# A change to a kernel

A Trainium2 kernel in raw Bass. Each change is traced through the code before it is run; then its result is given, and at the end why.

## The inputs

From the reference program:

~~~python
kernel_name = 'mk_adaln_attn_ffn_d2_seqx_r8_929da6'
~~~

The reference program's inputs, by name, type and shape:

~~~text
x: float32 [4, 256, 256]
fside_BxSxS_0: float32 [4, 256, 256]
cond_512: float32 [4, 64]
L0_cond_w: float32 [256]
L0_cond_u: float32 [256]
L0_attn_w_qkv: float32 [256, 768]
L0_attn_w_o: float32 [256, 256]
L0_attn_dw1: float32 [256, 1, 4, 128]
L0_attn_qkw: float32 [1, 4, 128, 4, 16]
L0_attn_dd_w: float32 [256, 1, 64]
L0_cond2_w: float32 [256]
L0_cond2_u: float32 [256]
L0_ffn_router_w: float32 [16, 256]
L0_ffn_w_gate: float32 [16, 256, 176]
L0_ffn_w_up: float32 [16, 256, 176]
L0_ffn_w_down: float32 [16, 176, 256]
L0_ffn_sh_gate: float32 [256, 704]
L0_ffn_sh_up: float32 [256, 704]
L0_ffn_sh_down: float32 [704, 256]
L0_ffn_sh_gate_w: float32 [256, 1]
L1_cond_w: float32 [256]
L1_cond_u: float32 [256]
L1_attn_wq: float32 [256, 256]
L1_attn_wk: float32 [256, 64]
L1_attn_wv: float32 [256, 64]
L1_attn_wo: float32 [256, 256]
L1_cond2_w: float32 [256]
L1_cond2_u: float32 [256]
L1_ffn_W1: float32 [8, 256, 512]
L1_ffn_b1: float32 [8, 512]
L1_ffn_W2: float32 [8, 512, 512]
L1_ffn_b2: float32 [8, 512]
L1_ffn_W3: float32 [8, 512, 256]
L1_ffn_b3: float32 [8, 256]
L1_ffn_Wg: float32 [256, 8]
L1_ffn_bg: float32 [8]
~~~

## The kernel

This version passes the check below. Parts that the changes do not touch are left out, as marked.

~~~python
from contextlib import ExitStack
import concourse.bass as bass
from concourse import mybir
import numpy as np
F32 = mybir.dt.float32
BF16 = mybir.dt.bfloat16
F16 = mybir.dt.float16
U32 = mybir.dt.uint32
ALU = mybir.AluOpType
ACT = mybir.ActivationFunctionType
X = mybir.AxisListType.X
P = 128
# ... lines 13 to 17 left out
N0, HD0 = 16, 16
# ... lines 19 to 62 left out
PROJ0, EVA0, EVD0, TAIL0, TAILD0 = 21, 18, 7, 6, 4
# ... lines 64 to 67 left out
class Steps:
    def __init__(self, eng, own):
        self.eng, self.own, self.n = eng, own, 0
        self.last = None
    def __call__(self, ins):
        ins.then_inc(self.own, 1)
        self.n += 1
        self.last = (self.own, self.n)
# ... lines 76 to 83 left out
def build(nc, d, out, slots0, made0, slots, split1, made1):
    ctx = ExitStack()
    with ctx:
# ... lines 87 to 138 left out
        rankq, rankkT = cut(2, 384), cut(2, 384)
# ... lines 140 to 203 left out
        before, begin = cut1(2, E1 + 1), cut1(2, E1 + 1)
# ... lines 205 to 220 left out
        ps = ctx.enter_context(nc.psum_tensor("ps", [P, 8, BANK], F32))
# ... lines 222 to 227 left out
        projected, evac_a, evac_d = sem("projected"), sem("evacuated_act"), sem("evacuated_dve")
# ... lines 229 to 488 left out
            st(pool.memset(vals1, 0.0))
            st.settle()
            for buf in range(2):
                pool.memset(kst[:, buf, :, :, 24:25], 1.0)
                ins = pool.memset(vals1[:, buf, :, :, 8:9], 1.0)
            ins.then_inc(pads_ready, 1)
            pool.wait_ge(slots_blank, 16 * (E1 + 2))
            for stage, taus in enumerate((range(HEAD), range(HEAD, HEAD + TT), range(HEAD + TT, TAU))):
                pool.wait_ge(slots_ready, stage + 1)
                for tau in taus:
                    for k in range(2):
                        pool.indirect_dma_start(slots[:], bass.IndirectOffsetOnAxis(ap=slot_ids[:, k, tau:tau + 1], axis=0),
                                                rows_out[:, tau], None).then_inc(scattered, 16)
            for j in range(TILES):
                pool.wait_ge(w_picked, j + 1)
                for half in range(SIZES[j]):
                    pool.wait_ge(y1_read, UNIT0[j] + half + 1)
                    ids = idslot[:, 2 * (j % 4) + half:2 * (j % 4) + half + 1]
                    pool.indirect_dma_start(made1[:], bass.IndirectOffsetOnAxis(ap=ids, axis=0), ytok[:, j % MADE, half], None,
                                            bounds_check=2 * NT - 1, oob_is_err=False).then_inc(made_out[j % MADE], 16)
            for n in range(MADE):
                pool.wait_ge(made_out[n], stored1(TILES - MADE + n))
        @block.scalar
        def _(act):
            st = Steps(act, act_own)
            act.wait_ge(ld["cond"], 16 * 2)
            st(act.activation(small[:, 16:24], wu[:, 0].rearrange("p i c -> p (i c)"), ACT.Exp))
            st.settle()
            act.activation(small[:, 24:32], small[:, 16:24], ACT.Exp, scale=-1.0).then_inc(c_act, 1)
            act.wait_ge(c_dve, 1)
            act.activation(small[:, 4:8], small[:, 0:4], ACT.Tanh, scale=0.5).then_inc(c_act, 1)
            act.wait_ge(c_dve, 2)
            act.activation(ek[:, :, 0:T], ek[:, :, 0:T], ACT.Exp).then_inc(c_act, 1)
            def exp_slice(n):
                act.wait_ge(euk_in, n + 1)
                act.activation(euk[:], euk[:], ACT.Exp).then_inc(euk_out, 1)
            exp_slice(0)
            def sigmoid_batch(b):
                if b:
                    act.wait_ge(xc_ready, b)
                act.activation(sig[:], xT[:, :, bass.ds(b * T, T)], ACT.Tanh, scale=0.5).then_inc(sig_ready, 1)
            act.wait_ge(ld["x"], 48)
            def outputs_turned(b):
                act.wait_ge(tail_pe, b * TAIL0 + 5)
                act.activation(oT.rearrange("p a t -> p (a t)"), ps[:, 2], ACT.Copy).then_inc(tail_act, 1)
            sigmoid_batch(0)
            act.wait_ge(c_dve, 8)
            act.activation(ek[:, :, T:], ek[:, :, T:], ACT.Exp).then_inc(c_act, 1)
            def hidden_out(b):
                for h in range(2):
                    act.wait_ge(projected, b * PROJ0 + 1 + h)
                    act.activation(hid[:, 2 * h:2 * h + 2].rearrange("p c t -> p (c t)"), ps[:, hidden_bank(h)],
                                   ACT.Gelu_apprx_tanh).then_inc(evac_a, 1)
            hidden_out(0)
            for b in range(B):
                for tt in range(TT):
                    if b and tt:
                        outputs_turned(b - 1)
                    act.wait_ge(projected, b * PROJ0 + 5 + 2 * tt)
                    act.activation(v0[:, tt], ps[:, value_bank(tt), 0:C], ACT.Copy).then_inc(evac_a, 1)
                    act.activation(dd[:, tt], ps[:, value_bank(tt), C:C + 64], ACT.Tanh).then_inc(evac_a, 1)
                    act.wait_ge(evac_d, b * EVD0 + 1 + 2 * tt)
                    q, k = (qk[:, tt, n].rearrange("p (n h) -> p n h", h=HD0) for n in range(2))
                    act.activation(qs[:, tt, :, 1], q, ACT.Copy)
                    act.activation(ks[:, tt, :, 0], k, ACT.Copy).then_inc(evac_a, 1)
                if b == 0:
                    sigmoid_batch(1)
                for u in TURNED_ACT:
                    act.wait_ge(projected, b * PROJ0 + 8 + u)
                    act.activation(turned(u), turned_bank(u), ACT.Copy).then_inc(evac_a, 1)
                def diagonals_pre(n):
                    if n >= 4:
                        act.wait_ge(s_ready, b * N0 + n - 3)
                    for tt in range(TT):
                        for i in range(2):
                            ins = act.activation(diag_pre[:, n % 4, 2 * tt + i], ident[:], ACT.Copy,
                                                 scale=mixw[:, tt, 1, 2 + i, n:n + 1])
                    ins.then_inc(dg_pre, 1)
                act.wait_ge(mix_ready, b + 1)
                for n in range(3):
# ... lines 569 to 576 stand in the diff
                    if n >= 2:
                        act.wait_ge(r_ready, b * N0 + n - 1)
                    if n >= 3:
                        act.wait_ge(h_done, b * N0 + n - 2)
                        act.wait_ge(t_ready, b * N0 + n - 2)
                    act.activation(prob[:, n % 3, 0:P], logit[:, s, 0:P], ACT.Exp, bias=nmax[:, s, 0:1], scale=-1.0,
                                   accum_out=rsum[:, s, 0:1])
                    act.activation(prob[:, n % 3, P:], logit[:, s, P:], ACT.Exp, bias=nmax[:, s, 1:2], scale=-1.0,
                                   accum_out=rsum[:, s, 1:2]).then_inc(p_exp, 1)
                def second_rank(n):
                    if n >= 2:
                        act.wait_ge(lmax, b * N0 + n - 1)
                    for tt, cols in enumerate((slice(0, P), slice(P, 384))):
                        ins = act.activation(second[:, n % 2, cols], rankq[:, 1, cols], ACT.Copy,
                                             scale=mixw[:, tt, 0, 3, n:n + 1])
                    ins.then_inc(second_ready, 1)
                def normalise(n):
                    act.wait_ge(r_ready, b * N0 + n + 1)
                    for tt, cols in enumerate((slice(0, P), slice(P, 384))):
                        ins = act.activation(prob[:, n % 3, cols], prob[:, n % 3, cols], ACT.Copy,
                                             scale=rinv[:, n % 2, tt:tt + 1])
                    ins.then_inc(p_norm, 1)
                def turn_out(n):
                    act.wait_ge(t_ready, b * N0 + n + 1)
                    if n >= 2:
                        act.wait_ge(pv_done, b * N0 + n - 1)
                    act.activation(probT[:, n % 2], ps[:, 2 + n % 2, 0:384], ACT.Copy).then_inc(t_read, 1)
# ... lines 604 to 609 stand in the diff
                        turn_out(2 * p - 2)
                        turn_out(2 * p - 1)
                    if 2 * p + 3 < N0:
                        diagonals_pre(2 * p + 3)
# ... lines 614 to 624 stand in the diff
                    if p == 1:
                        exp_slice(2 * b + 1)
                exp_slice(2 * b + 2)
                if 0 < b < B - 1:
                    hidden_out(b + 1)
                act.wait_ge(pv_done, b * N0 + N0)
                act.activation(owT.rearrange("p (a g) t -> p a (g t)", a=2), ps[:, 4:6], ACT.Copy).then_inc(tail_act, 1)
                if b + 2 < B:
                    sigmoid_batch(b + 2)
                if b == 0:
                    hidden_out(1)
            def gate0(cols, done):
                act.wait_ge(x_done, done)
                act.activation(hT[:, :, cols], xT[:, :, cols], ACT.Tanh, scale=0.5).then_inc(route_act, 1)
            gate0(slice(0, DONE0), B - 1)
            outputs_turned(B - 1)
            gate0(slice(DONE0, NT), B)
            act.wait_ge(route_dve, 2)
            act.activation(pr0, pr0, ACT.Exp).then_inc(route_act, 1)
            act.activation(sg0, lg0[:, :, E0], ACT.Tanh, scale=0.5).then_inc(route_act, 1)
            for q in range(TAU // 2):
                act.wait_ge(turned0, q + 1)
                act.activation(rows0[:, 0, 2 * q:2 * q + 2, 0:C], ps[:, 2 + q].rearrange("p (a c) -> p a c", c=C),
                               ACT.Copy).then_inc(rows0_ready, 1)
            for q in range(TAU // 2):
                act.activation(rows0[:, 1, 2 * q:2 * q + 2, 0:C], ps[:, 2 + q].rearrange("p (a c) -> p a c", c=C),
                               ACT.Copy).then_inc(rows0_ready, 1)
            act.wait_ge(euk_in, EARLY)
            act.activation(fac[:, 2, :, T:], fac[:, 2, :, T:], ACT.Exp)
            act.activation(fac[:, 3], fac[:, 3], ACT.Exp).then_inc(euk_out, 1)
            for u in range(SHUNITS):
                act.wait_ge(shgu_pe, u + 1)
                if u >= 2:
                    act.wait_ge(shmid_done, u - 1)
                rows = min(P, SH0 - u // 2 * P)
                act.activation(shact[0:rows, u % 2], ps[0:rows, shared_banks(u)], ACT.Silu).then_inc(sh_silu, 1)
            act.wait_ge(route_dve, 3)
            def shared_out(q):
                act.wait_ge(shdown_pe, 2 * q + 2)
                for half in range(2):
                    tau = 2 * q + half
                    ins = act.activation(sum0[:, tau], ps[:, shared_down_bank(tau), half * C:(half + 1) * C], ACT.Copy,
                                         scale=sg0[:, tau:tau + 1])
                ins.then_inc(sum0_done, 1)
            for q in range(SHD_EARLY // 2):
                shared_out(q)
            def tile_out0(j):
                act.wait_ge(XT0_pe, j + 1)
                act.activation(XT0[:, j % 2].rearrange("p k n -> p (k n)"), ps[:, j % 2, 0:C], ACT.Copy)\
                    .then_inc(XT0_ready, 1)
            def gated(j):
                act.wait_ge(gu0_pe, j + 1)
                if j >= 2:
                    act.wait_ge(mid0_done, j - 1)
                act.activation(act0[:, j % 2], ps[:, 2 + j % 2, 0:I0], ACT.Silu).then_inc(silu0, 1)
            def mid_out(j):
                act.wait_ge(midT0_pe, j + 1)
                if j >= 2:
                    act.wait_ge(down0_pe, j - 1)
                act.activation(midT0[0:HALF0, j % 2].rearrange("p k n -> p (k n)"), ps[0:HALF0, 4 + j % 2, 0:2 * P],
                               ACT.Copy).then_inc(midT0_ready, 1)
            tile_out0(0)
            tile_out0(1)
            gated(0)
            for j in range(TILES0):
                if j + 2 < TILES0:
                    tile_out0(j + 2)
                if j + 1 < TILES0:
                    gated(j + 1)
                mid_out(j)
            for q in range(SHD_EARLY // 2, TAU // 2):
                shared_out(q)
            def sigmoid1(b):
                cols = slice(b * T, (b + 1) * T)
                act.wait_ge(x0_done, b + 1)
                act.activation(hT[:, :, cols], xT[:, :, cols], ACT.Tanh, scale=0.5).then_inc(sig1_ready, 1)
            def exps1(i, k):
                u = 6 * i + k
                act.wait_ge(st1_pe, u + 1)
                if u >= 4:
                    act.wait_ge(pv1_pe, u - 3)
                act.activation(probT1[:, u % 4], ps[:, 2:4], ACT.Exp, scale=HD1 ** -0.5).then_inc(exp1_done, 1)
            def stacks_out(b, half):
                act.wait_ge(turn1_pe, 2 * b + half + 1)
                act.activation(kT1[:, b % 2, half], ps[:, 7].bitcast(F16)[:, 0:T], ACT.Copy)
                act.activation(qT1[:, b % 2, half].rearrange("p r t -> p (r t)"), ps[:, 6].bitcast(F16),
                               ACT.Copy).then_inc(turn1_read, 1)
            def maxed_out(i):
                act.wait_ge(turn2_pe, i + 1)
                act.activation(qT2[:, i % 2].rearrange("p r t -> p (r t)"), ps[:, 0].bitcast(F16),
                               ACT.Copy).then_inc(turn2_read, 1)
            def outputs_out(i):
                act.wait_ge(pv1_pe, 6 * i + 6)
                act.activation(oraw[:, i % 2], ps[:, 4:6], ACT.Copy).then_inc(oraw_read, 1)
            def o1T_out(b):
                act.wait_ge(fin1_pe, b + 1)
                act.activation(o1T[:, b % 2].rearrange("p a t -> p (a t)"), ps[:, 6], ACT.Copy).then_inc(fin1_read, 1)
# ... lines 722 to 727 left out
            def high_rows(q):
                act.wait_ge(turned_h, q + 1)
                high = rows_out.bitcast(F16)[:, 2 * q:2 * q + 2, 0:C]
                act.activation(high, ps[:, rows_bank(q)].rearrange("p (a c) -> p a c", c=C), ACT.Copy).then_inc(high_ready, 1)
            def high_chunk(n, q):
# ... lines 733 to 737 left out
                act.activation(piece_parts[:, n % 2, 0, cols], piece[:, n % 2, cols], ACT.Copy).then_inc(piece_high, 1)
# ... lines 739 to 774 left out
            for q in range(TAU // 2):
                act.wait_ge(base_pe, q + 1)
                act.activation(base[:, 2 * q:2 * q + 2].rearrange("p a c -> p (a c)"), ps[:, 2 + q], ACT.Copy)\
                    .then_inc(base_ready, 1)
            def tile_out(j):
                act.wait_ge(XT_pe, j + 1)
                n = SIZES[j] * P
                act.activation(XT[:, j % 2].rearrange("p a k n -> p (a k) n")[:, :, 0:n],
                               ps[:, 6].bitcast(F16).rearrange("p (b n) -> p b n", n=SLOTS)[:, :, 0:n], ACT.Copy)\
# ... lines 784 to 791 left out
            def rows_weighed(j):
# ... lines 793 to 795 left out
                for half in range(SIZES[j]):
                    u = UNIT0[j] + half
                    act.wait_ge(y1_ready, u + 1)
                    act.activation(ytok[:, j % MADE, half], ps[:, 4 + u % 2, 0:C], ACT.Copy,
# ... lines 800 to 813 left out
        def _(dve):
# ... lines 815 to 834 left out
            def slice_steps(n, nth, early=False, first=False):
# ... lines 836 to 855 left out
                def early_own_term():
# ... lines 857 to 860 left out
                    done["own"] = st.last
                def early_sums():
                    dve.wait_ge(*done["own"])
# ... lines 864 to 884 left out
                    if q == 0:
                        dve.wait_ge(*done["floor"])
                    part = den[:, q // 2, (q % 2) * P:(q % 2 + 1) * P]
                    st(dve.reciprocal(part, part))
                    done["invert"] = st.last
                def finish():
                    dve.wait_ge(*done["invert"])
                    st(dve.scalar_tensor_tensor(
                        fac[:, bass.ds(i, 1), :, cols].rearrange("p i c t -> p (i c) t"), num[:],
                        oscale[:, bass.ds(b, 1)], den[:], ALU.mult, ALU.mult))
                    st.settle()
                def finish_first(c):
                    if c == 0:
                        dve.wait_ge(sums_out, nth + 1)
                    dve.wait_ge(*done["invert"])
                    st(dve.scalar_tensor_tensor(fac[:, 0, c, cols], num[:, c], oscale[:, 0:1], den[:, c],
                                                ALU.mult, ALU.mult))
                    st.settle()
                    if c == 0:
                        dve.wait_ge(sig_ready, 1)
                    ins = dve.scalar_tensor_tensor(xc[:, c], sig[:, c], 1.0, fac[:, 0, c, cols], ALU.add, ALU.mult)
                    if c == 0:
                        cs(ins)
                    else:
                        st.tell(ins, xc_ready, 1)
                if first:
                    return [lambda: forward(num, ekv), lambda: backward(backn, ekv), own_term, lambda: forward(den, ek),
                            lambda: backward(backd, ek), first_sums, floor, lambda: invert(0), lambda: invert(1),
                            lambda: finish_first(0), lambda: invert(2), lambda: invert(3), lambda: finish_first(1)]
                return [*([] if early else [shifted]), lambda: forward(num, ekv), lambda: forward(den, ek),
                        lambda: backward(backn, ekv), lambda: backward(backd, ek),
                        *([early_own_term, early_sums] if early else [own_term]), floor, *(lambda q=q: invert(q) for q in range(4)), finish]
            for step in slice_steps(0, 0, first=True):
                step()
            def condition_batch(b, which, count):
                dve.wait_ge(sig_ready, count)
                st.tell(dve.scalar_tensor_tensor(xc[:], sig[:], 1.0, fac[:, which, :, bass.ds(b * T, T)], ALU.add, ALU.mult),
                        xc_ready, count)
            dve.wait_ge(ld["x"], 48)
            cs(dve.tensor_scalar(ek[:, :, T:], kT[:, :, T:], 30.0, None, ALU.min))
            dve.wait_ge(c_act, 4)
            st(dve.tensor_tensor(ekv[:, :, T:], ek[:, :, T:], kT[:, :, T:], ALU.mult))
            split = []
            def residual_first(b):
                dve.wait_ge(tail_pe, b * TAIL0 + 6)
                here = xT[:, :, b * T:(b + 1) * T]
                st.tell(dve.tensor_tensor(here, here, ps[:, 4].rearrange("p (m t) -> p m t", m=CT), ALU.add),
                        x_done, b + 1)
            def condition_rows(which, cols, act_done, done):
                dve.wait_ge(route_act, act_done)
                st.tell(dve.scalar_tensor_tensor(hT[:, :, cols], hT[:, :, cols], 1.0, fac[:, which, :, cols], ALU.add, ALU.mult),
                        h_ready, done)
            own_terms = [(i, c, cols) for i, cols in ((2, slice(T, NT)), (3, slice(0, NT))) for c in range(CT)]
            def own_term_bounded(n):
                i, c, cols = own_terms[n]
                return dve.tensor_scalar(fac[:, i, c, cols], kT[:, c, cols], wu[:, 1, i, c:c + 1], 30.0, ALU.add, ALU.min)
            st(dve.memset(vs[:, :, :, 1], 0.0))
            for b in range(B):
                def scaled_qk(tt, event):
                    dve.wait_ge(projected, b * PROJ0 + 3 + 3 * tt)
                    st(dve.tensor_scalar(qk[:, tt, 0], ps[:, qk_bank(tt), 0:C], HD0 ** -0.5, None, ALU.mult))
                    st.tell(dve.tensor_copy(qk[:, tt, 1], ps[:, qk_bank(tt), C:]), evac_d, b * EVD0 + event)
                def heads(ap):
                    return ap.rearrange("p (n h) -> p n h", h=HD0)
                def stack_heads(tt):
                    q, k = heads(qk[:, tt, 0]), heads(qk[:, tt, 1])
                    dve.wait_ge(evac_a, b * EVA0 + 4 + 3 * tt)
                    st(dve.scalar_tensor_tensor(qs[:, tt, :, 0], spread(dd[:, tt, 0:16], 2, HD0), 1.0, q,
                                                ALU.add, ALU.mult))
                    st.tell(dve.tensor_tensor(ks[:, tt, :, 1], k, spread(dd[:, tt, 16:32], 2, HD0), ALU.mult),
                            stacked, b * 4 + tt + 1)
                scaled_qk(0, 1)
                st.settle()
                stack_heads(0)
                dve.wait_ge(projected, b * PROJ0 + 4)
                flat = mixw.rearrange("p t c i m -> p (t c) i m")
                st.tell(dve.tensor_copy(mixw.rearrange("p t c i m -> p (t c i m)"), ps[:, 6]), evac_d, b * EVD0 + 2)
                st.settle()
                st(dve.tensor_tensor(sq, flat[:, :, 0:2], flat[:, :, 0:2], ALU.mult))
                st.settle()
# ... lines 965 to 971 stand in the diff
                stack_heads(1)
                if b:
                    residual_first(b - 1)
                for tt in range(TT):
                    q, k = heads(qk[:, tt, 0]), heads(qk[:, tt, 1])
                    st(dve.tensor_tensor(qw[:, tt].rearrange("p i (n h) -> p i n h", h=HD0), spread(q, 1, 2),
                                         spread(mixw[:, tt, 0, 0:2], 3, HD0), ALU.mult))
                    st.tell(dve.tensor_tensor(kw[:, tt].rearrange("p i (n h) -> p i n h", h=HD0), spread(k, 1, 2),
                                              spread(mixw[:, tt, 1, 0:2], 3, HD0), ALU.mult),
                            stacked, b * 4 + tt + 3)
                dve.wait_ge(norm_out, b + 1)
                st.tell(dve.tensor_tensor(flat[:, :, 2:4], flat[:, :, 2:4], spread(ms, 3, N0), ALU.mult),
                        mix_ready, b + 1)
                for at, u in enumerate(TURNED_DVE):
                    dve.wait_ge(projected, b * PROJ0 + 8 + u)
                    st.tell(dve.tensor_copy(turned(u), turned_bank(u)), evac_d, b * EVD0 + 4 + at)
                for tt in range(TT):
                    ins = dve.tensor_copy(vs[:, tt, :, 0], heads(v0[:, tt]))
                    if tt:
                        st.tell(ins, values_ready, b + 1)
                    else:
                        st(ins)
                dve.wait_ge(mix_ready, b + 1)
                for i, part in enumerate((fold, fold_tmp)):
                    st(dve.tensor_tensor(part, spread(mixw[:, :, 3, i], 3, N0), spread(mixw[:, :, 3, 2 + i], 2, N0), ALU.mult))
                dve.wait_ge(projected, b * PROJ0 + 18)
# ... lines 998 to 1005 stand in the diff
                def fold_values(n):
                    if n >= 4:
                        dve.wait_ge(pv_done, b * N0 + n - 3)
# ... lines 1009 to 1016 stand in the diff
                    s = n % 2
                    dve.wait_ge(s_ready, b * N0 + n + 1)
                    dve.wait_ge(second_ready, b * N0 + n + 1)
                    if n >= 2:
                        dve.wait_ge(p_exp, b * N0 + n - 1)
                    for tt in range(TT):
                        ins = dve.scalar_tensor_tensor(logit[:, s, tiles[tt]], rankq[:, 0, tiles[tt]],
                                                       mixw[:, tt, 0, 2, n:n + 1], ps[:, s, tiles[tt]],
                                                       ALU.mult, ALU.add)
                    st.tell(ins, s_read, b * N0 + n + 1)
                def maximum(n):
                    s = n % 2
                    for tt in range(TT):
                        ins = dve.tensor_tensor_reduce(logit[:, s, tiles[tt]], logit[:, s, tiles[tt]],
                                                       second[:, s, tiles[tt]], -1.0, 3.0e38, ALU.add, ALU.min,
                                                       nmax[:, s, tt:tt + 1])
                    st.tell(ins, lmax, b * N0 + n + 1)
                def mix(n):
                    dve.wait_ge(p_norm, b * N0 + n + 1)
                    if n % 2 or n == N0 - 2:
                        dve.wait_ge(h_done, b * N0 + n)
                    for i in range(2):
                        for tt in range(TT):
                            w = mixw[:, tt, 2, i, n:n + 1]
                            dst = mixq[:, i, tiles[tt]]
                            if n == 0:
                                ins = dve.tensor_scalar(dst, prob[:, n % 3, tiles[tt]], w, None, ALU.mult)
                            else:
                                ins = dve.scalar_tensor_tensor(dst, prob[:, n % 3, tiles[tt]], w, dst, ALU.mult, ALU.add)
                    st.tell(ins, h_done, b * N0 + n + 1)
                def invert(n):
# ... lines 1048 to 1055 stand in the diff
                        if p:
                            fold_values(2 * p)
                        dve.wait_ge(s_read, b * N0 + 2 * p + 1)
                        first_rank(2 * p + 1)
                        maximum(2 * p)
                        dve.wait_ge(s_read, b * N0 + 2 * p + 2)
                    if p == N0 // 2 and b == 0:
                        for step in own[9:12]:
                            step()
                        condition_batch(1, 0, 2)
                    if p:
                        mix(2 * p - 2)
                    else:
                        fold_values(0)
                    if p < N0 // 2:
                        maximum(2 * p + 1)
                        invert(2 * p)
                    if p:
                        mix(2 * p - 1)
                    else:
                        fold_values(1)
                    if p < N0 // 2:
                        invert(2 * p + 1)
                    if 0 < p < N0 // 2:
                        fold_values(2 * p + 1)
                    for step in extra.get(p, []):
# ... lines 1082 to 1088 stand in the diff
                    dve.wait_ge(tail_pe, b * TAIL0 + 1 + i)
                    st.tell(dve.tensor_copy(mixqT[:, i], ps[:, 2 + i, 0:384]), tail_dve, b * TAILD0 + 1 + i)
                for step in late_own[1:] + following[1:2]:
                    step()
                dve.wait_ge(tail_pe, b * TAIL0 + 3)
                for tt in range(TT):
                    turned_own = ps[:, 4 + tt].rearrange("p (n e h) -> p e n h", e=2, h=HD0)[:, 0]
                    st(dve.scalar_tensor_tensor(heads(o_tok[:, tt]), spread(dd[:, tt, 32:48], 2, HD0), 1.0, turned_own,
                                                ALU.add, ALU.mult))
# ... lines 1098 to 1105 stand in the diff
                                         ps[:, 2:4, i * C:(i + 1) * C].rearrange("p t (n h) -> p t n h", h=HD0),
                                         spread(mixw[:, :, 2, 2 + i], 3, HD0), ALU.mult))
                st.settle()
                st(dve.tensor_tensor(o_tok, o_tok, o_tmp[:, 0], ALU.add))
                st.settle()
                st.tell(dve.tensor_tensor(o_tok, o_tok, o_tmp[:, 1], ALU.add), tail_dve, b * TAILD0 + 4)
# ... lines 1112 to 1118 stand in the diff
            residual_first(B - 1)
            own_term_bounded(2)
            def below_maximum(lg, pr, mx, told):
                n = pr.shape[2]
                st(dve.tensor_reduce(mx, lg[:, :, 0:n], X, ALU.max))
                st.settle()
                st.tell(dve.tensor_tensor(pr, lg[:, :, 0:n], spread(mx, 2, n), ALU.subtract), route_dve, told)
            def shares(pr, mx, act_done):
                dve.wait_ge(route_act, act_done)
                st(dve.tensor_reduce(mx, pr, X, ALU.add))
                st.settle()
                st(dve.reciprocal(mx, mx))
                st.settle()
                st(dve.tensor_tensor(pr, pr, spread(mx, 2, pr.shape[2]), ALU.mult))
                st.settle()
            def choose(pr, top, idf, taus):
                for tau in taus:
                    st(dve.max(top[:, tau], pr[:, tau]))
                st.settle()
                for tau in taus:
                    st(dve.max_index(idx0[:, tau], top[:, tau], pr[:, tau]))
                st.settle()
                part = slice(taus.start, taus.stop)
                st(dve.tensor_copy(idf[:, part], idx0[:, part]))
                st.settle()
            condition_rows(1, slice(DONE0, NT), 2, 2)
            st.tell(own_term_bounded(3), euk_in, EARLY)
            dve.wait_ge(ld["moe0"], 8 * 16)
            st(dve.memset(sums0[:, 0], 0.0))
            st(dve.memset(ones16, 1.0))
            dve.wait_ge(route_pe, 2)
            st.tell(dve.tensor_copy(lg0, ps[:, 0].rearrange("p (a n) -> p a n", n=64)[:, :, 0:E0 + 1]), route_dve, 1)
            st.settle()
            below_maximum(lg0, pr0, mx0, 2)
            shares(pr0, mx0, 3)
            dve.wait_ge(route_act, 4)
            st.tell(dve.tensor_scalar(sg0, sg0, 0.5, 0.5, ALU.mult, ALU.add), route_dve, 3)
            choose(pr0, top0, idf0, range(TAU))
            st(dve.tensor_reduce(mx0, top0[:, :, 0:K0], X, ALU.add))
            st.settle()
            st(dve.tensor_scalar(mx0, mx0, 1e-9, None, ALU.max))
            st.settle()
            st(dve.reciprocal(mx0, mx0))
            st.settle()
            st(dve.tensor_tensor(top0, top0, spread(mx0, 2, 8), ALU.mult))
            st.settle()
            def mark(k):
                st(dve.tensor_copy(rows0.bitcast(U32)[:, k % 2, :, C], ids0[:, k]))
                return dve.tensor_copy(rows0[:, k % 2, :, C + 1], top0[:, :, k])
            for k in range(K0):
                st(dve.tensor_tensor(oh0[:, k], spread(iota[:], 1, TAU), spread(idf0[:, :, k], 2, E0), ALU.is_equal))
            st.settle()
            st(dve.tensor_reduce(sel0.rearrange("p a e -> p (a e)"), oh0.rearrange("p k a e -> p (a e) k"), X, ALU.add))
            st.settle()
            for tau in range(TAU):
                st(dve.tensor_tensor(sums0[:, tau + 1], sums0[:, tau], sel0[:, tau], ALU.add))
                st.settle()
            dve.sem_inc(sel0_ready, 1)
            dve.wait_ge(ranks0_pe, 1)
            ranks = ps[:, 1, 0:TAU * E0].rearrange("p (a e) -> p a e", e=E0)
            st(dve.tensor_tensor(place0, ranks, spread(iota_rows0[:, 0:E0], 1, TAU), ALU.add))
            st.settle()
            for k in range(K0):
                st(dve.tensor_tensor(placed0[:, k], oh0[:, k], place0, ALU.mult))
            for k in range(2):
                st(mark(k))
            st.settle()
            st(dve.tensor_reduce(slotf0.rearrange("p k a -> p (k a)"), placed0.rearrange("p k a e -> p (k a) e"), X,
                                 ALU.add))
            st.settle()
            st.tell(dve.tensor_copy(slot_ids0, slotf0.rearrange("p k a -> p (k a)")), slots0_ready, 1)
            def shared_mid(u):
                m, half = divmod(u, 2)
                rows = min(P, SH0 - m * P)
                dve.wait_ge(sh_silu, u + 1)
                dve.tensor_tensor(shmid[0:rows, m, half * 512:(half + 1) * 512], ps[0:rows, shared_banks(u, 1)],
                                  shact[0:rows, u % 2], ALU.mult).then_inc(shmid_done, 1)
            shared_mid(0)
            count = ps[:, 1, TAU * E0:(TAU + 1) * E0]
            st(dve.tensor_tensor(begun0, spread(count, 2, TAU), spread(full_units0[:], 1, E0), ALU.is_ge))
# ... lines 1199 to 1236 left out
            for u in range(2, SHUNITS):
                shared_mid(u)
                if u >= 6:
                    split[u]()
# ... lines 1241 to 1257 left out
            late = [step for n in range(FIRST_LATE, 4 * B) for step in slice_steps(n, n, early=True)]
            middle(0)
            for j in range(TILES0):
# ... lines 1261 to 1264 left out
                for step in late[j * len(late) // TILES0:(j + 1) * len(late) // TILES0]:
                    step()
# ... lines 1267 to 1333 left out
            def normalise(i):
                b, half = divmod(i, 2)
                dve.wait_ge(oturn_pe, i + 1)
                sums = ps[:, 6:8].rearrange("p t (x c) -> p (t x) c", c=32)[:, :, 8]
                rin = rinv1[:, i % 2]
                st(dve.reciprocal(rin, sums))
                st.settle()
                for tt in range(TT):
                    o = ps[:, 6 + tt].rearrange("p (r g c) -> p r g c", g=4, c=32)[:, :, :, 0:HD1]
                    scale = rin[:, tt * 16:(tt + 1) * 16].rearrange("p (r g) -> p r g", g=4)
                    dst = otok1[:, b % 2, tt, half * P:(half + 1) * P].rearrange("p (g r d) -> p r g d", r=REP, d=HD1)
                    ins = dve.tensor_tensor(dst, o, spread(scale, 3, HD1), ALU.mult)
                    if tt:
                        st.tell(ins, onorm_done, i + 1)
                    else:
                        st(ins)
# ... lines 1350 to 1431 left out
            for i in range(2 * B):
                b, half = divmod(i, 2)
                for k in range(6):
# ... lines 1435 to 1444 left out
                    if i and k == (2 if i == 2 * B - 1 else 0):
                        normalise(i - 1)
# ... lines 1447 to 1470 left out
            normalise(2 * B - 1)
# ... lines 1472 to 1559 left out
        def _(pe):
# ... lines 1561 to 1564 left out
            def hidden_first():
                for k in range(CT):
# ... lines 1567 to 1570 left out
                    for c in range(4):
                        ins = mm(ps[:, hidden_bank(c // 2), (c % 2) * T:(c % 2 + 1) * T], dw1[:, k, c * P:(c + 1) * P],
                                 xc[:, k], k + c % 2 == 0, k == CT - 1, True)
                        if k and c % 2:
                            ins.then_inc(projected, 1)
            def hidden0(b, h):
# ... lines 1577 to 1583 left out
                ins.then_inc(projected, 1)
            def queries_keys(b, tt):
                for k in range(CT):
                    ins = mm(ps[:, qk_bank(tt)], xc[:, k, tt * P:(tt + 1) * P], wqkv[:, k, 0:2 * C], k == 0, k == CT - 1)
                ins.then_inc(projected, 1)
            def values_gates(b, tt):
# ... lines 1590 to 1592 left out
                ins.then_inc(projected, 1)
            def mixing0(b):
                pe.wait_ge(evac_a, b * EVA0 + 2)
# ... lines 1596 to 1601 left out
                ins.then_inc(projected, 1)
# ... lines 1603 to 1608 left out
            for b in range(B):
                for u in range(10):
# ... lines 1611 to 1613 left out
                    if u in (0, 3):
                        pe.wait_ge(evac_a, b * EVA0 + 5 + u)
                    if u == 8:
                        pe.wait_ge(evac_a, b * EVA0 + 12)
# ... lines 1618 to 1622 left out
                    ins.then_inc(projected, 1)
# ... lines 1624 to 1635 left out
                pe.wait_ge(evac_a, b * EVA0 + 13)
                scores(0)
                pe.wait_ge(evac_a, b * EVA0 + 16)
                for i in range(2):
# ... lines 1640 to 1643 left out
                    ins.then_inc(projected, 1)
                pe.wait_ge(evac_d, b * EVD0 + 5)
                for i in range(2):
# ... lines 1647 to 1650 left out
                    ins.then_inc(projected, 1)
                def second_terms(p):
                    for n in (2 * p, 2 * p + 1):
                        pe.wait_ge(dg_pre, b * N0 + n + 1)
                        for blk, (tt, s) in enumerate(CAUSAL):
                            for i in range(2):
                                ins = mm(ps[:, n % 2, blk * P:(blk + 1) * P], rankkT[:, i, blk * P:(blk + 1) * P],
# ... lines 1658 to 1685 left out
                pe.wait_ge(evac_a, b * EVA0 + 18)
# ... lines 1687 to 2201 left out
~~~

## The check

Each version is built for the chip and then run in the instruction-level simulator with its race detector on. The run must end, and the outputs must be finite and agree with the reference within bounds. A version can fail by a data race, a semaphore race, a deadlock, NaN or inf, wrong values, a read of memory that it has not written, or a refusal by the build. The simulator fills memory that was never written with NaN and refuses most reads of bytes that still belong to an earlier tile.

## Change 1, to the kernel above

~~~diff
--- before.py
+++ after.py
@@ -569,8 +569,6 @@
                     diagonals_pre(n)
                 act.wait_ge(projected, b * PROJ0 + 19)
                 act.activation(rankq[:, 1], ps[:, 3, 0:384], ACT.Copy).then_inc(evac_a, 1)
-                act.wait_ge(projected, b * PROJ0 + 21)
-                act.activation(rankkT[:, 1], ps[:, 5, 0:384], ACT.Copy).then_inc(evac_a, 1)
                 def exps(n):
                     s = n % 2
                     act.wait_ge(lmax, b * N0 + n + 1)
@@ -604,6 +602,8 @@
                 act.wait_ge(evac_a, b * EVA0 + 17)
                 second_rank(0)
                 second_rank(1)
+                act.wait_ge(projected, b * PROJ0 + 21)
+                act.activation(rankkT[:, 1], ps[:, 5, 0:384], ACT.Copy).then_inc(evac_a, 1)
                 for p in range(N0 // 2 + 1):
                     pair = (2 * p, 2 * p + 1)
                     if p:
@@ -614,11 +614,16 @@
                     for n in pair:
                         if n < N0:
                             exps(n)
+                    if p == 0:
+                        normalise(0)
+                        normalise(1)
                     for n in pair:
                         if n + 2 < N0:
                             second_rank(n + 2)
+                    if p == 0:
+                        diagonals_pre(4)
                     for n in pair:
-                        if n < N0:
+                        if p and n < N0:
                             normalise(n)
                             if n % 2 == 0 and n + 4 < N0:
                                 diagonals_pre(n + 4)
@@ -965,7 +970,7 @@
                 st(dve.tensor_reduce(ms, sq, X, ALU.add))
                 st.settle()
                 st.tell(dve.tensor_scalar(ms, ms, 1.0 / N0, 1e-6, ALU.mult, ALU.add), norm_in, b + 1)
-                for step in split[3:4]:
+                for step in split[2:3]:
                     step()
                 scaled_qk(1, 3)
                 st.settle()
@@ -998,8 +1003,6 @@
                 st.tell(dve.tensor_copy(rankq[:, 0], ps[:, 2, 0:384]), evac_d, b * EVD0 + 6)
                 st.settle()
                 st(dve.tensor_tensor(fold, fold, fold_tmp, ALU.add))
-                for step in split[4:6]:
-                    step()
                 st.settle()
                 own_head = fold.rearrange("p t m n -> p t (m n)")[:, :, 0::N0 + 1]
                 st(dve.tensor_tensor(own_head, own_head, dd[:, :, 48:64], ALU.add))
@@ -1009,8 +1012,12 @@
                     dve.tensor_tensor(folded[:, n % 4].rearrange("p t (n h) -> p t n h", h=HD0),
                                       v0.rearrange("p t (n h) -> p t n h", h=HD0), spread(fold[:, :, n], 3, HD0),
                                       ALU.mult).then_inc(folded_ready, 1)
+                for step in split[3:4]:
+                    step()
                 dve.wait_ge(projected, b * PROJ0 + 20)
                 st.tell(dve.tensor_copy(rankkT[:, 0], ps[:, 4, 0:384]), evac_d, b * EVD0 + 7)
+                for step in split[4:6]:
+                    step()
                 st.settle()
                 tiles = (slice(0, P), slice(P, 384))
                 def first_rank(n):
@@ -1048,8 +1055,12 @@
                     dve.wait_ge(p_exp, b * N0 + n + 1)
                     st.tell(dve.reciprocal(rinv[:, n % 2], rsum[:, n % 2]), r_ready, b * N0 + n + 1)
                 own, following = slice_steps(2 * b + 1, 2 * b + 1), slice_steps(2 * b + 2, 2 * b + 2)
-                extra = {0: split[6:12] + own[0:1], 1: own[1:2], 2: own[2:3], 3: own[3:4], 4: own[4:5], 5: own[5:6],
-                         7: own[6:9] + following[0:1]}
+                if b:
+                    extra = {0: split[6:8], 1: split[8:10], 2: split[10:12] + own[0:1], 3: own[1:2], 4: own[2:3], 5: own[3:4],
+                             6: own[4:6], 7: own[6:8] + following[0:1]}
+                else:
+                    extra = {0: own[0:1], 1: own[1:2], 2: own[2:3], 3: own[3:4], 4: own[4:5], 5: own[5:6],
+                             7: own[6:9] + following[0:1]}
                 for p in range(N0 // 2 + 1):
                     if p < N0 // 2:
                         first_rank(2 * p)
@@ -1082,7 +1093,7 @@
                         step()
                     if p == 3 and 0 < b < B - 1:
                         condition_batch(b + 1, 0, b + 2)
-                late_own = own[9:12] if b else []
+                late_own = own[8:12] if b else []
                 for step in late_own[0:1]:
                     step()
                 for i in range(2):
@@ -1098,8 +1109,6 @@
                 st.settle()
                 flat_o = o_tok.rearrange("p t c -> p (t c)")
                 st.tell(dve.tensor_tensor(flat_o, flat_o, ps[:, 6], ALU.add), tail_dve, b * TAILD0 + 3)
-                for step in following[2:3]:
-                    step()
                 dve.wait_ge(tail_pe, b * TAIL0 + 4)
                 for i in range(2):
                     st(dve.tensor_tensor(o_tmp[:, i].rearrange("p t (n h) -> p t n h", h=HD0),
@@ -1112,7 +1121,7 @@
                 split = following
                 if b == B - 1:
                     condition_rows(1, slice(0, DONE0), 1, 1)
-                    for step in split[3:6]:
+                    for step in split[2:6]:
                         step()
             own_term_bounded(0)
             own_term_bounded(1)
~~~

### Trace

1. Hunks in order.
- ACT 569: the copy of `ps[:, 5, 0:384]` into `rankkT[:, 1]`, with its wait `projected` +21 and its `evac_a` increment, is taken out from before `exps`.
- ACT 604: the same pair comes back after `second_rank(0)` and `second_rank(1)`.
- ACT 614: at p = 0 both `normalise` calls run before `second_rank(2)` and `second_rank(3)`, then `diagonals_pre(4)`; the later loop skips p = 0.
- DVE 970: the step run after `norm_in` becomes `split[2:3]`.
- DVE 998 and 1009: `split[4:6]` moves after the `rankkT[:, 0]` copy, and `split[3:4]` runs before it.
- DVE 1048: `extra` is split by `b`; for b >= 1 `own[0:1]` goes from p = 0 to p = 2.
- DVE 1082: `late_own` is `own[8:12]`.
- DVE 1098: `following[2:3]` is removed there.
- DVE 1112: the last batch runs `split[2:6]`.

2. Does `evac_a` keep its numbering? `EVA0` is 18. A batch gives 2 from `hidden_out`, 3 per `tt` for 6, then the `TURNED_ACT` copies, then `rankq` and `rankkT`. The line `act.wait_ge(evac_a, b * EVA0 + 17)` sits after the `rankq` copy, and PE waits for 18 before its later terms. So `rankq` is 17 and `rankkT` is 18. After the change `rankq` still increments first, the wait for 17 needs only `rankq`, and `rankkT` follows as 18. No wait for 18 stands on ACT between them. `second_rank(0)` and `second_rank(1)` have no `lmax` wait, because that is under `if n >= 2`. Numbering and progress hold.

3. Can the moved copy be late for PE? `pe.wait_ge(evac_a, b * EVA0 + 18)` holds PE until the copy is complete, because the increment is attached to the activation itself. The wait `projected` +21 travels with the copy. PE's production of event 21 follows waits on `evac_a` +16 and `evac_d` +5, neither of which depends on `second_rank`. This closes.

4. Can p = 0 on ACT block with `normalise` early? `normalise(0)` waits `r_ready` +1 and `normalise(1)` waits `r_ready` +2. On DVE at p = 0 the order is `first_rank(0)`, `first_rank(1)`, `maximum(0)`, `fold_values(0)`, `maximum(1)`, `invert(0)`, `fold_values(1)`, `invert(1)`. The inverts wait `p_exp` +1 and +2, which `exps(0)` and `exps(1)` give before the normalises. `first_rank(2)`, which needs `second_ready` +3 from `second_rank(2)`, is issued only after `invert(1)`. So there is no cycle here. `diagonals_pre(4)` waits `s_ready` +1, already met, since `exps(0)` needed `lmax` +1, which came from scores 0. The order of `dg_pre` stays 3, 4, 5.

5. Are the slice steps still run once each and in order? The ordinary list has 12 entries: 0 `shifted`, 1 and 2 the two forwards, 3 and 4 the backwards, 5 `own_term`, 6 `floor`, 7 to 10 `invert`, 11 `finish`. For `following`: 0 at p = 7, 1 after the `mixqT` copies, then in the next batch 2, 3, 4:6, and `extra` gives 6:8, 8:10, 10:12. For `own` with b >= 1: 0 at p = 2, 1 at p = 3, 2 at p = 4, 3 at p = 5, 4:6 at p = 6, 6:8 at p = 7, then 8:12 as `late_own`. For b = 0: 0 to 5 at p = 0 to 5, 6:9 at p = 7, and `own[9:12]` at p = 8. None is lost or doubled. After the last batch, `split[2:6]` follows 0 and 1, and `split[u]()` takes u from 6. The order within each list closes.

6. Is the conditioning of b = 2 served in time? `condition_batch(b + 1, 0, b + 2)` at p = 3 with b = 1 reads the result of slice 2, whose `finish` is `split[11]` at p = 2. This is in order.

7. Does ACT get the shifted slice when it asks? ACT has `if p == 1: exp_slice(2 * b + 1)`, untouched by the diff, and `exp_slice(n)` begins `act.wait_ge(euk_in, n + 1)`. For b = 1 this is slice 3 and a wait for `euk_in` >= 4. The body of `shifted` is left out, so which entry raises `euk_in` must be inferred from printed lines. `exp_slice` runs for 0, then 2b+1 and 2b+2 in each batch, hence for slices 0 to 2B, each needing one count more. After that, `own_term_bounded(3)` tells `euk_in` to `EARLY`, for the columns of `fac[:, 2, :, T:]` and `fac[:, 3]`, the slices after 2B. Thus each ordinary slice supplies one count from its own list, and entry 0 is the earliest place from which slice 3 could supply it.

8. Where is entry 0 of slice 3 now? With b = 1, `own = slice_steps(3, 3)`, and `own[0:1]` is the tail of `extra[2]`. `extra.get(p, [])` is run at the end of DVE's iteration, after both inverts. Before the change it was at the end of p = 0.

9. Run both queues at b = 1, where `b * N0` is 16.
- ACT p = 1: `exps(2)`, `exps(3)` bring `p_exp` to 20; `second_rank(4)`, `second_rank(5)`; `normalise(2)`, `diagonals_pre(6)`, `normalise(3)`; then the wait `euk_in` >= 4.
- DVE p = 1 ends with `split[8:10]`, which belong to slice 2.
- DVE p = 2: `first_rank(4)`, `fold_values(4)`, `first_rank(5)`, `maximum(4)`, `mix(2)` with `p_norm` 19, `maximum(5)`; then `invert(4)` does `dve.wait_ge(p_exp, b * N0 + n + 1)`, that is 21.
- Count 21 comes only from `exps(4)`, in ACT's iteration p = 2, behind the wait on `euk_in`.
- `own[0]`, which would release ACT, is behind `invert(4)` and `invert(5)` on DVE.

Each queue waits for an instruction that stands later in the other queue.

10. Can anything break the cycle? The Trainium skill's PSUM page calls the ScalarE and VectorE queues strict FIFO, so neither can step over its blocked instruction. `p_exp` is incremented only in `exps`. Steps `split[6:10]` belong to slice 2, whose exponential `exp_slice(2)` had to be fed in batch 0 by `following[0:1]`. Batch 0 itself is safe: its `extra[0]` still holds `own[0:1]`, ahead of ACT's p = 1. Since the code tests `0 < b < B - 1`, a second batch exists.

11. Weighing. The ACT reorderings and the rank copy close on their counters, and the step partition closes. The late `own[0:1]` for b >= 1 leaves ACT at `euk_in` >= 4 and DVE at `p_exp` >= 21, on every schedule. The one inferred link is that `shifted` or a later entry raises `euk_in`, which the counting to `EARLY` supports. The forecast is that batch 0 will run and batch 1 will stop in a deadlock before any output is compared.

Verdict before the run: it deadlocks (chance of passing: 4 in 100).

### Result

The version deadlocked.

~~~text
DeadlockException: Deadlock detected!
simulate(): machine quiescent with 54 timeline(s) still parked — deadlock:
  core 0 I-102: parked on SemWait { wait: SyncWait { sync_type: semaphore, id: 141, ant_name: Some("residual_done"), wait_mode: sem_ge_imm, wait_value: Some(4), wait_reg: None }, receive_overhead_ns: 0 }
  core 0 I-2012: parked on SemWait { wait: SyncWait { sync_type: semaphore, id: 115, ant_name: Some("cond_sums_in"), wait_mode: sem_ge_imm, wait_value: Some(4), wait_reg: None }, receive_overhead_ns: 35 }
  core 0 I-3005: parked on SemWait { wait: SyncWait { sync_type: semaphore, id: 113, ant_name: Some("euk_in"), wait_mode: sem_ge_imm, wait_value: Some(4), wait_reg: None }, receive_overhead_ns: 8 }
[cut]
~~~

## Trying a fix

Step 9 found this fault: I-3005 is parked on `euk_in` at 4, ACT's p = 1 wait in batch 1. The list is cut before any `p_exp` entry. ACT's call must follow the delayed `own[0:1]`; moving it keeps the new slice schedule.

~~~diff
--- before.py
+++ after.py
@@ -628,5 +628,5 @@
                             if n % 2 == 0 and n + 4 < N0:
                                 diagonals_pre(n + 4)
-                    if p == 1:
+                    if p == (3 if b else 1):
                         exp_slice(2 * b + 1)
                 exp_slice(2 * b + 2)
~~~

For b >= 1, `own[0:1]` ends DVE's p = 2 and needs ACT only through `exps(5)`. ACT now waits at the end of p = 3, after everything DVE needs before `own[1:2]`. Batch 0 keeps its pairing. No count or space changes. The remaining risk is a race hidden by the deadlock, in slice steps whose bodies are left out, or an unseen wait around `cond_sums_in`; both look modest. Chance of passing: 87 in 100.

The patched version passed the check.

The run confirms that the deadlock is gone and that no race it hid showed; the patched version was not run on a chip. The patch cures the fault, keeps the whole change, and gives up only the earlier place of ACT's exponential for `b >= 1`. "needs ACT only through `exps(5)`" holds as the latest place in ACT's queue: `mix(3)` also waits on `p_norm`. By the printed waits, p = 2 would also do.

## Why change 1 failed

A wait in one in-order queue must not stand ahead of anything that the other queue needs before it can signal. The rule is in the code's waits, with the Trainium skill's PSUM page stating that ScalarE and VectorE queues are strict FIFO. The first kernel was protected in every batch by `own[0:1]` at p = 0, ahead of ACT's p = 1. A chip would hang as well, though that was not run.

The trace in hindsight. The forecast was right. Steps 8 and 9 decided it, and they hold.

Step 7 inferred from printed lines that slice 3's own list raises `euk_in`, at the left-out `shifted` at the earliest; the stop at 4, and the pass once the wait moves behind `own[0]`, support it. Step 10 took a second batch from `0 < b < B - 1`, which alone proves little; the stop at slice 3's count supports that batch 1 was reached. Step 6 relied on the left-out mapping from slice number to `fac` columns; the patched version leaves that schedule untouched.

To carry over. When a step that feeds another engine is moved later in an interleaved loop, find the other engine's wait for it and check that no instruction ahead of the step's new place needs something issued behind that wait. Do so for each batch in which the schedules differ.
